# A change to a kernel

A Trainium2 kernel in raw Bass. Each change is traced through the code before it is run; then its result is given, and at the end why.

## The inputs

From the reference program:

~~~python
kernel_name = 'mk_recurrent_d1_jaxref_r8_135a6a'
_drawn_inputs = setup_inputs
def setup_inputs(seed: int=0):
    np.random.seed(seed)
    _w = jnp.asarray
    def _L0_attn_setup():
        import jax, jax.numpy as jnp
        import numpy as np
        NH = 16
        key = jax.random.key(seed)
        ks = jax.random.split(key, 5)
        B, T, D = (2, 256, 256)
        scale = 0.02
        return {'x': jax.random.normal(ks[0], (B, T, D), dtype=jnp.float32), 'Wq': jax.random.normal(ks[1], (D, D), dtype=jnp.float32) * scale, 'Wk': jax.random.normal(ks[2], (D, D), dtype=jnp.float32) * scale, 'Wv': jax.random.normal(ks[3], (D, D), dtype=jnp.float32) * scale, 'Wo': jax.random.normal(ks[4], (D, D), dtype=jnp.float32) * scale}
    _L0_attn_in = _L0_attn_setup()
    def _L0_ffn_setup():
        import jax, jax.numpy as jnp
        import numpy as np
        DIM = 256
        HID = 704
        ZERO_POINT = 128.0
        def _qlinear(x, wq, scale):
            W = (wq.astype(jnp.float32) - ZERO_POINT) * scale[:, None]
            return jnp.einsum('bsd,hd->bsh', x, W)
        key = jax.random.key(seed)
        ks = jax.random.split(key, 7)
        B, S = (4, 256)
        sg = jax.random.uniform(ks[1], (HID,)) * (0.02 / np.sqrt(DIM)) + 0.0001
        su = jax.random.uniform(ks[3], (HID,)) * (0.02 / np.sqrt(DIM)) + 0.0001
        sd = jax.random.uniform(ks[5], (DIM,)) * (0.02 / np.sqrt(HID)) + 0.0001
        return {'x': jax.random.normal(ks[0], (B, S, DIM), dtype=jnp.float32), 'wq_gate': jax.random.randint(ks[2], (HID, DIM), 0, 32, dtype=jnp.int32), 's_gate': sg, 'wq_up': jax.random.randint(ks[4], (HID, DIM), 0, 32, dtype=jnp.int32), 's_up': su, 'wq_down': jax.random.randint(ks[6], (DIM, HID), 0, 32, dtype=jnp.int32), 's_down': sd}
    _L0_ffn_in = _L0_ffn_setup()
    _d = {'L0_attn_x': _L0_attn_in['x'], 'L0_attn_Wq': _L0_attn_in['Wq'], 'L0_attn_Wk': _L0_attn_in['Wk'], 'L0_attn_Wv': _L0_attn_in['Wv'], 'L0_attn_Wo': _L0_attn_in['Wo'], 'L0_ffn_wq_gate': _L0_ffn_in['wq_gate'], 'L0_ffn_s_gate': _L0_ffn_in['s_gate'], 'L0_ffn_wq_up': _L0_ffn_in['wq_up'], 'L0_ffn_s_up': _L0_ffn_in['s_up'], 'L0_ffn_wq_down': _L0_ffn_in['wq_down'], 'L0_ffn_s_down': _L0_ffn_in['s_down']}
    _x0 = _d['L0_attn_x']
    _d['L0_attn_x'] = jax.random.normal(jax.random.fold_in(jax.random.key(seed), 1), (4, 512, 256), dtype=_x0.dtype)
    del _x0
    return _d
def setup_inputs(seed=0):
    import zlib
    import numpy as np
    out = dict(_drawn_inputs(seed))
    spreads = {}
    factors = {'L0_attn_Wq': 8.0,
     'L0_attn_Wk': 8.0,
     'L0_attn_Wv': 8.0,
     'L0_attn_Wo': 8.0,
     'L0_ffn_s_gate': 8.0,
     'L0_ffn_s_up': 8.0,
     'L0_ffn_s_down': 8.0}
    for name, (base, spread) in spreads.items():
        noise = np.random.default_rng([zlib.crc32(name.encode()), seed]).standard_normal(out[name].shape)
        drawn = base * np.exp(spread * noise) if base else spread * noise
        out[name] = jnp.asarray(drawn.astype(out[name].dtype))
    for name, factor in factors.items():
        out[name] = (out[name] * factor).astype(out[name].dtype)
    return out
~~~

## The kernel

This version passes the check below. Parts that the changes do not touch are left out, as marked.

~~~python
from contextlib import ExitStack
import concourse.bass as bass
from concourse import mybir
ALU = mybir.AluOpType
ACT = mybir.ActivationFunctionType
F32 = mybir.dt.float32
F32R = mybir.dt.float32r
BF16 = mybir.dt.bfloat16
I32 = mybir.dt.int32
P = 128
B, T, D = 4, 512, 256
NH, HD = 16, 16
HID = 704
KD = D // P
TT = T // P
HT = -(-HID // P)
HIDP = HT * P
GH = 4
NG = NH // GH
HH = NH // 2
UNITS = GH * TT
SLOTS = 10
RC = T // HD
ROWC = 3 * HD
# ... lines 25 to 28 left out
LOWEST = -3e38
MAGIC = float(0x5F3759DF)
NEWTON = 4
LN_STEPS = 2 * TT + 3 + 3 * NEWTON
# ... lines 33 to 39 stand in the diff
def slot_blocks(k):
    if k < GH:
# ... lines 42 to 48 left out
def build(nc, x, wqkvT, woT, wgT, wuT, wdT, sg, su, sd, out):
    with ExitStack() as ctx:
        def sb(name, shape, dt=F32):
            return ctx.enter_context(nc.sbuf_tensor(name, shape, dt))
        def sem(name):
            return ctx.enter_context(nc.semaphore(name))
        ps = ctx.enter_context(nc.psum_tensor("ps", [P, 8, 512], F32))
        qp = sb("qp", [P, NH, T], F32R)
        kp = sb("kp", [P, NH, T], F32R)
        pt = sb("pt", [P, SLOTS, T])
        vt = sb("vt", [P, TT, NH, HD + 1])
        xin = sb("xin", [P, TT, D])
        xh = sb("xh", [P, KD, T], F32R)
        xl = sb("xl", [P, KD, T], F32R)
        wh = sb("wh", [P, KD, 3 * D], F32R)
        wl = sb("wl", [P, KD, 3 * D], F32R)
# ... lines 65 to 68 left out
        wdh = sb("wdh", [P, HT, D], F32R)
        wdl = sb("wdl", [P, HT, D], F32R)
        hh = sb("hh", [P, HT, T], F32R)
        hl = sb("hl", [P, HT, T], F32R)
        xn = sb("xn", [P, TT, D])
        zbuf = sb("zbuf", [P, 3, T])
        zs = zbuf[:, 0, :]
        zc = zbuf[:, 1, :]
        lc = zbuf[:, 2, :]
        rl = sb("rl", [P, RC])
# ... lines 79 to 81 left out
        u = sb("u", [P, TT, D])
        fth = sb("fth", [P, D])
        tri = sb("tri", [P, T], BF16)
# ... lines 85 to 91 stand in the diff
        mv = sb("mv", [P, TT, 2])
        nw = sb("nw", [P, 4, TT])
        nwi = sb("nwi", [P, 2, TT], I32)
        sgt = sb("sgt", [P, 3, HT])
        hsg = sb("hsg", [P, HT])
        qk_dram = nc.dram_tensor("qk_scratch", [2, 2, HH, 2, HD, T], F32, kind="Internal").ap()
        z_dram = nc.dram_tensor("z_scratch", [NG, P, T], F32, kind="Internal").ap()
        rl_dram = nc.dram_tensor("rl_scratch", [2, HH, T], F32, kind="Internal").ap()
        zero_dram = nc.dram_tensor("zero_scratch", [2, HH, T], F32, kind="Internal").ap()
        x_loaded = sem("x_loaded")
# ... lines 102 to 108 stand in the diff
        l_loaded = [sem("l_loaded_a"), sem("l_loaded_b")]
        rl_stored = sem("rl_stored")
        z_loaded = [sem("z_loaded_a"), sem("z_loaded_b")]
        res_loaded, out_stored = sem("res_loaded"), sem("out_stored")
        consts, pool_step, gu_float, wd_float = map(sem, ("consts", "pool_step", "gu_float", "wd_float"))
        qp_zero, kp_zero, kp_ones, dve_const = map(sem, ("qp_zero", "kp_zero", "kp_ones", "dve_const"))
        hi_done, lo_done, sc_step = map(sem, ("hi_done", "lo_done", "sc_step"))
        ln_step, xn_done, xt_ready, xhi_done, xlo_done = map(
            sem, ("ln_step", "xn_done", "xt_ready", "xhi_done", "xlo_done"))
        qk_ready, qhi_done, qlo_done, v_ready, v_done = map(
            sem, ("qk_ready", "qhi_done", "qlo_done", "v_ready", "v_done"))
# ... lines 120 to 133 stand in the diff
        raw_o = flat[:, n_qkv:n_qkv + n_o]
        raw_gu = flat[:, n_qkv + n_o:n_qkv + n_o + n_gu]
# ... lines 136 to 141 stand in the diff
        @block.sync
        def _(sp):
            sp.dma_start(xin[:], x[0].rearrange("(i p) d -> p i d", p=P)).then_inc(x_loaded, 16)
# ... lines 145 to 152 left out
            sp.dma_start(sgt[:, 1, :], su).then_inc(sc_loaded, 16)
            sp.dma_start(sdb[:], sd.rearrange("(a d) -> a d", a=1).to_broadcast([P, D])).then_inc(sd_loaded, 16)
            sp.wait_ge(qp_zero, 1)
# ... lines 156 to 184 stand in the diff
                sp.wait_ge(rl_stored, 16 * (2 * b + half + 1))
                sp.dma_start(lc, rl_dram[half].rearrange("h (o n) -> h o n", o=1).to_broadcast([HH, HD, T])
                             ).then_inc(z_loaded[half], 16)
            def c_rows(b, g):
                sp.wait_ge(ct_copied, NG * b + g + 1)
                sp.dma_start(qp[ROWC:ROWC + 2, GH * g:GH * (g + 1), :].bitcast(F32),
                             ctr[:].bitcast(F32)).then_inc(c_loaded, 16)
            def store_out(b, p):
                sp.wait_ge(out_done, 2 * b + p + 1)
                sp.dma_start(out[b].rearrange("(i p) d -> p i d", p=P)[:, 2 * p:2 * p + 2, :],
# ... lines 195 to 201 stand in the diff
                    sp.dma_start(buf[again:again + HD, heads, :].bitcast(F32),
                                 qk_dram[w, half, :, 0].rearrange("h d n -> d h n")).then_inc(pack_loaded[half], 16)
# ... lines 204 to 236 stand in the diff
            sp.wait_ge(out_stored, 32 * B)
        @block.tensor
        def _(pe):
            def split3(dst, lh, ll, rh, rl, start, stop):
                nc.tensor.matmul(dst, lh, rh, start=start, stop=False)
                nc.tensor.matmul(dst, lh, rl, start=False, stop=False)
                return nc.tensor.matmul(dst, ll, rh, start=False, stop=stop)
# ... lines 244 to 271 stand in the diff
                        for k in range(KD):
                            rows = slice(i * P, (i + 1) * P)
                            dst = ps[:, ST0 + n, (i % 2) * D:(i % 2 + 1) * D]
                            last = split3(dst, xh[:, k, rows], xl[:, k, rows], wh[:, k, 2 * D:], wl[:, k, 2 * D:],
                                          k == 0, k == KD - 1)
                    last.then_inc(v_ready, 1)
            def gate_up(b, m, between=None):
                banks = (GA, GB) if m % 2 == 0 else (MI, BZ)
# ... lines 280 to 295 stand in the diff
                        if between and (w, k) != (1, 1):
                            between(2 * w + k)
                last.then_inc(gu_ready, 1)
                if between:
                    between(3)
            def maxima_slot(b, g, k):
                if k == 0 and g % 2 == 0:
                    pe.wait_ge(pack_loaded[g // 2], 16 * 5 * (b + 1))
# ... lines 304 to 322 stand in the diff
                                            kp[:, h, 0:w], start=True, stop=True)
# ... lines 324 to 336 stand in the diff
                        for k in range(2):
                            dst = ps[:, SM0 + n, (i % 2) * D:(i % 2 + 1) * D]
                            last = split3(dst, zh[:, k, rows], zl[:, k, rows], woh[:, k, :], wol[:, k, :],
                                          k == 0, k == 1)
                    last.then_inc(o_ready, 1)
# ... lines 342 to 357 left out
            def values(b, g, js, stage):
# ... lines 359 to 363 left out
                for j in js:
                    for a in range(GH):
                        k, c = SLOT_OF[a, j]
                        last = nc.tensor.matmul(ps[32 * a:32 * a + HD + 1, BZ, j * P:],
# ... lines 368 to 420 stand in the diff
            nc.scalar.copy(wh[:].rearrange("p k n -> p (k n)"), raw_qkv).then_inc(hi_done, 1)
            act_e.wait_ge(wo_loaded, 16)
            nc.scalar.copy(woh[:].rearrange("p k n -> p (k n)"), raw_o).then_inc(hi_done, 1)
            def split_gu_hi():
                for w in range(2):
                    act_e.wait_ge(gu_float, w + 1)
                    nc.scalar.copy(guh[:, w].rearrange("p k n -> p (k n)"),
                                   raw_gu[:, w * KD * HIDP:(w + 1) * KD * HIDP]).then_inc(hi_done, 1)
            def split_x(b):
                for k in range(KD):
                    act_e.wait_ge(xt_ready, KD * b + k + 1)
                    if k == 0 and not first(b):
# ... lines 433 to 474 stand in the diff
                if first(b):
                    act_e.wait_ge(wd_float, 1)
                    nc.scalar.copy(wdh[:].rearrange("p m n -> p (m n)"), raw_d).then_inc(hi_done, 1)
                    act_e.wait_ge(lo_done, 5)
                for g in range(NG):
                    for k in range(SLOTS):
                        act_e.wait_ge(st_ready, SLOTS * (NG * b + g) + k + 1)
                        if k in (0, 4, 8) and not (first(b) and g == 0):
# ... lines 483 to 502 stand in the diff
            pool.reg_mov(spare, 1)
            nc.gpsimd.memset(ident[:], 0.0).then_inc(pool_step, 1)
# ... lines 505 to 520 left out
            def split_z(b, half):
# ... lines 522 to 528 left out
                nc.gpsimd.tensor_tensor(zl[:, half, :], zc, zh[:, half, :].bitcast(F32),
# ... lines 530 to 537 stand in the diff
                    carry(pool, spare)
                    nc.gpsimd.tensor_scalar(hh[:, m, :], act[:, m % 2, :], 1.0, 1.0, ALU.mult, ALU.mult).then_inc(hhi_done, 1)
                    pool.wait_ge(hhi_done, HT * b + m + 1)
                    nc.gpsimd.tensor_tensor(hl[:, m, :], act[:, m % 2, :], hh[:, m, :].bitcast(F32),
                                            ALU.subtract).then_inc(hlo_done, 1)
                if first(b):
# ... lines 544 to 551 stand in the diff
                        step = (4, 3, 2)[k // GH]
                        diag = blocks[:, 0:4:step, :] if k >= GH else blocks[:, 0:1, :]
                        carry(pool, spare)
                        nc.gpsimd.affine_select(out=diag, in_=diag, compare_op=ALU.is_ge, fill=0.0, base=0,
# ... lines 556 to 570 stand in the diff
                s = [LN_STEPS * b]
                def step(ins, wait=True):
                    s[0] = s[0] + 1
                    ins.then_inc(ln_step, 1)
                    if wait:
# ... lines 576 to 582 stand in the diff
                for i in range(TT):
                    step(nc.vector.bn_aggr(mv[:, i, :], stats[:, i, :]), i == TT - 1)
# ... lines 585 to 595 left out
            def split_gu_lo():
                for w in range(2):
                    dve.wait_ge(hi_done, 3 + w)
                    nc.vector.tensor_tensor(gul[:, w].rearrange("p k n -> p (k n)"),
                                            raw_gu[:, w * KD * HIDP:(w + 1) * KD * HIDP],
                                            guh[:, w].rearrange("p k n -> p (k n)").bitcast(F32),
                                            ALU.subtract).then_inc(lo_done, 1)
            def invert_sums(b, half):
                if half or not first(b):
                    dve.wait_ge(zn_done, 2 * b + half)
                dve.wait_ge(l_loaded[half], 16 * (b + 1))
                nc.vector.reciprocal(rl[:], rl[:]).then_inc(rl_done, 1)
            def norm_z(b, half):
                dve.wait_ge(z_loaded[half], 48 * (b + 1))
                nc.vector.tensor_tensor(zc, zc, lc, ALU.mult).then_inc(zn_done, 1)
            def hidden(b, m):
                gbank, ubank = (GA, GB) if m % 2 == 0 else (MI, BZ)
                a = act[:, m % 2, :]
                n = HT * b + m + 1
                dve.wait_ge(tanh_done, n)
                nc.vector.scalar_tensor_tensor(a, a, 1.0, ps[:, gbank, :], ALU.add, ALU.mult).then_inc(gate_done, 1)
                dve.wait_ge(gate_done, n)
                nc.vector.scalar_tensor_tensor(a, ps[:, ubank, :], sgt[:, 2, m:m + 1], a,
                                               ALU.mult, ALU.mult).then_inc(h_done, 1)
# ... lines 620 to 631 left out
            def negate(b, g):
                n = NG * b + g + 1
# ... lines 634 to 648 stand in the diff
                    dve.wait_ge(o_ready, k)
# ... lines 650 to 656 left out
            def yield_wait(b, n):
                if n == 0:
                    if isinstance(b, int) and b == B - 1:
# ... lines 660 to 675 stand in the diff
                for k in range(KD):
# ... lines 677 to 726 stand in the diff
                                    ALU.subtract).then_inc(lo_done, 1)
            dve.wait_ge(hi_done, 2)
            nc.vector.tensor_tensor(wol[:].rearrange("p k n -> p (k n)"), raw_o,
                                    woh[:].rearrange("p k n -> p (k n)").bitcast(F32),
# ... lines 731 to 741 stand in the diff
def kernel(**inputs):
    import numpy as np
    import concourse.bacc as bacc
    from concourse.bass_utils import run_bass_kernel_spmd as run
# ... lines 746 to 752 stand in the diff
        "wuT": np.pad(a["ffn_wq_up"].T, ((0, 0), (0, pad))),
        "wdT": np.pad(a["ffn_wq_down"].T, ((0, pad), (0, 0))),
# ... lines 755 to 765 left out
~~~

## The check

Each version is built for the chip and then run in the instruction-level simulator with its race detector on. The run must end, and the outputs must be finite and agree with the reference within bounds. A version can fail by a data race, a semaphore race, a deadlock, NaN or inf, wrong values, a read of memory that it has not written, or a refusal by the build. The simulator fills memory that was never written with NaN and refuses most reads of bytes that still belong to an earlier tile. The race detector takes semaphore waits and drains, with what follows from them, as order. Queue order serves between TensorE's matmuls and transposes, except in the row-tile case below; on another engine it does not order a compute instruction's write after an earlier compute instruction's read, whatever the distance. It also counts as data races, when nothing orders them, two engines on one PSUM bank and 32-partition quadrant, reads included; two matmuls from different row tiles of one tiling mode into one bank and quadrant; and two Pool instructions in which different Q7 cores both read or both write the same 16 partitions, the cores being counted from each operand's start partition. A wait on an engine's compute instruction covers its earlier compute instructions. Most reads of SBUF or PSUM bytes last written under another tensor's name are refused, padding included.

## Change 1, to the kernel above

~~~diff
--- before.py
+++ after.py
@@ -33,7 +33,9 @@
 SM0, SM1, ST0, ST1, BZ, GA, GB, MI = range(8)
 MAX_RING = ((SM0, SM1, ST0, ST1), (SM0, SM1, GA))
 ST_RING = (GB, ST0, ST1)
-QK_BANKS = (MI, SM0, SM1, MI)
+QK_BANKS = (GA, SM0, GA, SM1)
+CT = slice(2 * P, 3 * P)
+TILE_SLOTS = {m: [divmod(4 * (m - 1) + q, SLOTS) for q in range(4)] for m in range(1, HT)}
 def max_bank(g, k):
     ring = MAX_RING[g // 2]
     return ring[(SLOTS * g + k) % 4] if g < 2 else ring[k % 3]
@@ -85,7 +87,6 @@
         ident = sb("ident", [P, P])
         sdb = sb("sdb", [P, D])
         cn = sb("cn", [P, P])
-        cr = sb("cr", [P, UNITS], F32R)
         ctr = sb("ctr", [32, P], F32R)
         mx = sb("mx", [P, UNITS])
         stats = sb("stats", [P, TT, 6])
@@ -102,7 +103,7 @@
         wqkv_loaded, wo_loaded, gu_loaded, wd_loaded = map(
             sem, ("wqkv_loaded", "wo_loaded", "gu_loaded", "wd_loaded"))
         sc_loaded, sd_loaded, zero_stored = map(sem, ("sc_loaded", "sd_loaded", "zero_stored"))
-        qk_stored = [sem("qk_stored_a"), sem("qk_stored_b")]
+        qk_stored = [sem(f"qk_stored_{c}") for c in range(4)]
         pack_loaded = [sem("pack_loaded_a"), sem("pack_loaded_b")]
         c_loaded = sem("c_loaded")
         z_stored = sem("z_stored")
@@ -120,14 +121,14 @@
         gu_ready, tanh_done, gate_done, h_done, hhi_done, hlo_done = map(
             sem, ("gu_ready", "tanh_done", "gate_done", "h_done", "hhi_done", "hlo_done"))
         f_ready, f_done, fth_done, u_done = map(sem, ("f_ready", "f_done", "fth_done", "u_done"))
-        sm_ready, max_done, cr_done, cn_done, ct_ready, ct_copied = map(
-            sem, ("sm_ready", "max_done", "cr_done", "cn_done", "ct_ready", "ct_copied"))
+        sm_ready, max_done, cn_done, ct_ready, ct_copied = map(
+            sem, ("sm_ready", "max_done", "cn_done", "ct_ready", "ct_copied"))
         st_ready, exp_done, mask_done, pv_done, z_copied = map(
             sem, ("st_ready", "exp_done", "mask_done", "pv_done", "z_copied"))
         rl_done, zn_done, zhi_done, o_ready, o_used, out_done = map(
             sem, ("rl_done", "zn_done", "zhi_done", "o_ready", "o_used", "out_done"))
         zlo_done = [sem("zlo_done_a"), sem("zlo_done_b")]
-        stage = [pt[:, 2 * c:2 * c + 2, :] for c in range(4)]
+        stage = [act[:], xn[:].rearrange("p i d -> p (i d)").rearrange("p (s n) -> p s n", s=2)] * 2
         flat = pt[:].rearrange("p s n -> p (s n)")
         n_qkv, n_o, n_gu = KD * 3 * D, KD * D, 2 * KD * HIDP
         raw_qkv = flat[:, 0:n_qkv]
@@ -136,6 +137,8 @@
         raw_d = zbuf[:].rearrange("p a n -> p (a n)")
         def first(b):
             return isinstance(b, int) and b == 0
+        def last(b):
+            return isinstance(b, int) and b == B - 1
         def carry(engine, register):
             engine.reg_alu(register, register, 1, ALU.bitwise_or)
         block = ctx.enter_context(nc.Block())
@@ -156,29 +159,30 @@
             sp.dma_start(zero_dram, qp[64:66, 0:HH, :].bitcast(F32)).then_inc(zero_stored, 16)
             sp.wait_ge(kp_zero, 1)
             sp.wait_ge(dve_const, 1)
-            sp.dma_start(kp[ROWC:ROWC + 2, :, :].bitcast(F32), act[0:HD, :, :]).then_inc(kp_ones, 16)
+            sp.dma_start(kp[ROWC:ROWC + 2, :, :].bitcast(F32), u[0:HD, :, :]).then_inc(kp_ones, 16)
             sp.dma_start(raw_d.bitcast(I32).rearrange("p (m n) -> p m n", m=HT),
                          wdT.rearrange("(m p) n -> p m n", p=P)).then_inc(wd_loaded, 16)
             sp.wait_ge(zero_stored, 16)
             sp.wait_ge(kp_ones, 16)
-            def z_trip(b, g):
-                half, part = g // 2, 64 * (g % 2)
+            def store_z(b, g):
                 sp.wait_ge(z_copied, NG * b + g + 1)
                 sp.dma_start(z_dram[g], zs).then_inc(z_stored, 16)
                 sp.wait_ge(z_stored, 16 * (NG * b + g + 1))
+            def load_z(b, g):
+                half, part = g // 2, 64 * (g % 2)
                 if g == 0 and not first(b):
                     sp.wait_ge(zlo_done[1], b)
                 if g == 2:
                     sp.wait_ge(zlo_done[0], b + 1)
                 rows = z_dram[g].rearrange("(a r) n -> a r n", a=GH)
                 sp.dma_start(zbuf[part:part + 64, 1, :], rows[:, 0:HD, :]).then_inc(z_loaded[half], 16)
-                if g % 2 == 1:
-                    if g == 3:
-                        sp.wait_ge(rl_stored, 16 * (2 * b + 1))
-                    elif not first(b):
-                        sp.wait_ge(rl_stored, 32 * b)
-                    sums = z_dram[g - 1:g + 1].rearrange("g (a r) (d c) -> (g a) r d c", a=GH, c=RC)
-                    sp.dma_start(rl[:], sums[:, HD, :, :]).then_inc(l_loaded[half], 16)
+            def load_sums(b, half):
+                if half == 1:
+                    sp.wait_ge(rl_stored, 16 * (2 * b + 1))
+                elif not first(b):
+                    sp.wait_ge(rl_stored, 32 * b)
+                sums = z_dram[2 * half:2 * half + 2].rearrange("g (a r) (d c) -> (g a) r d c", a=GH, c=RC)
+                sp.dma_start(rl[:], sums[:, HD, :, :]).then_inc(l_loaded[half], 16)
             def rl_trip(b, half):
                 sp.wait_ge(rl_done, 2 * b + half + 1)
                 sp.dma_start(rl_dram[half], rl[:]).then_inc(rl_stored, 16)
@@ -195,7 +199,10 @@
                              xin[:, 2 * p:2 * p + 2, :]).then_inc(out_stored, 16)
             def stack(b, half):
                 heads = slice(HH * half, HH * (half + 1))
-                sp.wait_ge(qk_stored[half], 64 * (b + 1))
+                if not first(b):
+                    sp.wait_ge(st_ready, NG * SLOTS * b - (0 if half else 2 * SLOTS))
+                for c in (2 * half, 2 * half + 1):
+                    sp.wait_ge(qk_stored[c], 32 * (b + 1))
                 for w, buf, both, again in ((0, qp, 0, 2 * HD), (1, kp, HD, 0)):
                     sp.dma_start(buf[both:both + 2 * HD, heads, :].bitcast(F32),
                                  qk_dram[w, half].rearrange("h s d n -> (s d) h n")).then_inc(pack_loaded[half], 16)
@@ -204,33 +211,46 @@
                 sp.dma_start(qp[ROWC:ROWC + 2, heads, :].bitcast(F32), zero_dram).then_inc(pack_loaded[half], 16)
             def batch(b):
                 if not first(b):
-                    sp.wait_ge(st_ready, NG * SLOTS * b)
-                stack(b, 0)
-                if not first(b):
-                    rl_trip(b - 1, 1)
+                    store_z(b - 1, 3)
+                    load_sums(b - 1, 1)
                 stack(b, 1)
                 if not first(b):
-                    sp.wait_ge(xn_done, TT * (b + 1))
-                    sp.dma_start(xin[:], x[b - 1].rearrange("(i p) d -> p i d", p=P)).then_inc(res_loaded, 16)
+                    load_z(b - 1, 2)
+                    load_z(b - 1, 3)
+                    rl_trip(b - 1, 1)
                 c_rows(b, 0)
-                if not first(b):
-                    store_out(b - 1, 0)
-                    store_out(b - 1, 1)
-                c_rows(b, 1)
                 if first(b):
                     sp.wait_ge(xn_done, TT)
                 else:
+                    store_out(b - 1, 0)
+                    store_out(b - 1, 1)
                     sp.wait_ge(out_stored, 32 * b)
-                sp.dma_start(xin[:], x[b + 1].rearrange("(i p) d -> p i d", p=P)).then_inc(x_loaded, 16)
-                for g in range(NG):
-                    if g + 2 < NG:
-                        c_rows(b, g + 2)
-                    if g == 2:
-                        rl_trip(b, 0)
-                    z_trip(b, g)
+                sp.dma_start(xin[:], x[B - 1 if last(b) else b + 1].rearrange("(i p) d -> p i d", p=P)
+                             ).then_inc(x_loaded, 16)
+                c_rows(b, 1)
+                c_rows(b, 2)
+                store_z(b, 0)
+                load_z(b, 0)
+                c_rows(b, 3)
+                store_z(b, 1)
+                load_z(b, 1)
+                load_sums(b, 0)
+                if not last(b):
+                    sp.wait_ge(xn_done, TT * (b + 2))
+                    sp.dma_start(xin[:], x[b].rearrange("(i p) d -> p i d", p=P)).then_inc(res_loaded, 16)
+                rl_trip(b, 0)
+                store_z(b, 2)
+                if not last(b):
+                    stack(b + 1, 0)
+            stack(0, 0)
             batch(0)
-            with sp.Fori(1, B) as b:
+            with sp.Fori(1, B - 1) as b:
                 batch(b)
+            batch(B - 1)
+            store_z(B - 1, 3)
+            load_sums(B - 1, 1)
+            load_z(B - 1, 2)
+            load_z(B - 1, 3)
             rl_trip(B - 1, 1)
             store_out(B - 1, 0)
             store_out(B - 1, 1)
@@ -244,28 +264,25 @@
             def transpose_x(b):
                 pe.wait_ge(xn_done, TT * (b + 1))
                 if not first(b):
-                    pe.wait_ge(ct_copied, NG * b)
+                    pe.wait_ge(max_done, NG * SLOTS * b)
                 for k in range(KD):
                     for i in range(TT):
                         last = nc.tensor.transpose(ps[:, SM0 + k, i * P:(i + 1) * P],
                                                    xn[:, i, k * P:(k + 1) * P], ident[:])
                     last.then_inc(xt_ready, 1)
-            def project_qk(b):
-                pe.wait_ge(xlo_done, KD * (b + 1))
-                if first(b):
-                    pe.wait_ge(hi_done, 1)
-                    pe.wait_ge(lo_done, 1)
-                for c, bank in enumerate(QK_BANKS):
-                    half, which = c // 2, c % 2
-                    if c == 0 and not first(b):
-                        pe.wait_ge(f_done, TT * b)
-                    if c == 3:
-                        pe.wait_ge(qlo_done, 4 * b + 1)
-                    col = which * D + half * P
-                    for k in range(KD):
-                        last = split3(ps[:, bank, :], wh[:, k, col:col + P], wl[:, k, col:col + P],
-                                      xh[:, k, :], xl[:, k, :], k == 0, k == KD - 1)
-                    last.then_inc(qk_ready, 1)
+            def project_qk(b, c):
+                if c == 0:
+                    pe.wait_ge(xlo_done, KD * (b + 1))
+                    if first(b):
+                        pe.wait_ge(hi_done, 1)
+                        pe.wait_ge(lo_done, 1)
+                if c == 2:
+                    pe.wait_ge(qlo_done, 4 * b + 1)
+                col = (c % 2) * D + (c // 2) * P
+                for k in range(KD):
+                    mm = split3(ps[:, QK_BANKS[c], :], wh[:, k, col:col + P], wl[:, k, col:col + P],
+                                xh[:, k, :], xl[:, k, :], k == 0, k == KD - 1)
+                mm.then_inc(qk_ready, 1)
             def project_v(b):
                 for n in range(2):
                     for i in (2 * n, 2 * n + 1):
@@ -280,16 +297,20 @@
                 if m == 0 and first(b):
                     pe.wait_ge(hi_done, 4)
                     pe.wait_ge(lo_done, 4)
-                if m == 0 and not first(b):
-                    pe.wait_ge(exp_done, NG * SLOTS * b)
-                if m == 1:
-                    pe.wait_ge(qlo_done, 4 * b + 4)
-                    if not first(b):
-                        pe.wait_ge(z_copied, NG * b)
+                if m == 0:
+                    pe.wait_ge(qlo_done, 4 * b + 3)
+                if m == 1 and not first(b):
+                    pe.wait_ge(f_done, TT * b)
                 if m >= 2:
                     pe.wait_ge(h_done, HT * b + m - 1)
                 cols = slice(m * P, (m + 1) * P)
                 for w in range(2):
+                    if w == 1 and m == 0 and not first(b):
+                        pe.wait_ge(exp_done, NG * SLOTS * b)
+                    if w == 1 and m == 1 and not first(b):
+                        pe.wait_ge(z_copied, NG * b)
+                    if w == 1 and m == HT - 1:
+                        pe.wait_ge(ct_copied, NG * b + 1)
                     for k in range(KD):
                         last = split3(ps[:, banks[w], :], guh[:, w, k, cols], gul[:, w, k, cols],
                                       xh[:, k, :], xl[:, k, :], k == 0, k == KD - 1)
@@ -304,19 +325,21 @@
                 if k == 0 and first(b) and g == 0:
                     pe.wait_ge(kp_ones, 16)
                 n = SLOTS * g + k
-                if g == 0 and k == 0:
-                    pe.wait_ge(qlo_done, 4 * b + 3)
+                if g == 0 and k == 1:
+                    pe.wait_ge(qlo_done, 4 * b + 4)
                 if g == 0 and k == 2:
                     pe.wait_ge(v_done, 2 * b + 2)
-                if g > 0 and k == 0:
-                    pe.wait_ge(ct_copied, NG * b + g)
-                if g == 1 and k == 2 and not first(b):
-                    pe.wait_ge(o_used, 2 * b)
+                if g == 1 and k in (6, 7) and not first(b):
+                    pe.wait_ge(o_used, 2 * (b - 1) + k - 5)
                 if g == 2 and k == 2:
                     pe.wait_ge(h_done, HT * b + 5)
                 depth = len(MAX_RING[g // 2])
-                if k >= depth:
+                if g < 2 and n >= depth:
                     pe.wait_ge(max_done, NG * SLOTS * b + n - depth + 1)
+                if g >= 2 and (g, k) != (2, 2):
+                    before = {0: (g - 1, 6 if g == 2 else 9), 1: (g - 1, 7 if g == 2 else 7), 2: (g - 1, 8)}
+                    pg, pk = before[k] if k < depth else (g, k - depth)
+                    pe.wait_ge(max_done, NG * SLOTS * b + SLOTS * pg + pk + 1)
                 for a, i, c in max_blocks(k):
                     h, w = GH * g + a, (i + 1) * P
                     last = nc.tensor.matmul(ps[:, max_bank(g, k), c:c + w], qp[:, h, i * P:(i + 1) * P],
@@ -324,13 +347,15 @@
                 last.then_inc(sm_ready, 1)
             def transpose_c(b, g):
                 pe.wait_ge(cn_done, 2 * (NG * b + g + 1))
-                nc.tensor.transpose(ps[:, SM0, 0:P], cn[:], ident[:]).then_inc(ct_ready, 1)
-            def project_out(b):
+                if g < 2:
+                    pe.wait_ge(h_done, HT * b + (4 if g == 0 else HT))
+                dst = ps[:, BZ, 0:P] if g == 0 else ps[:, MI, CT]
+                nc.tensor.transpose(dst, cn[:], ident[:]).then_inc(ct_ready, 1)
+            def project_out(b, over_maxima=True):
                 for half in range(2):
                     pe.wait_ge(zlo_done[half], b + 1)
-                pe.wait_ge(ct_copied, NG * (b + 1) + 1)
-                out_tiles()
-            def out_tiles():
+                if over_maxima:
+                    pe.wait_ge(max_done, NG * SLOTS * (b + 1) + 14)
                 for n in range(2):
                     for i in (2 * n, 2 * n + 1):
                         rows = slice(i * P, (i + 1) * P)
@@ -368,53 +393,63 @@
                                                 vt[:, j, GH * g + a, :], pt[:, k, c:c + T - j * P],
                                                 start=(j == 0), stop=(j == 2))
                 last.then_inc(pv_done, 1)
-            def project_down(b, i):
-                if i == 0:
+            def project_down(b, i, ms):
+                if ms[0] == 0 and i == 0:
                     pe.wait_ge(hlo_done, HT * (b + 1))
                     if first(b):
                         pe.wait_ge(hi_done, 5)
                         pe.wait_ge(lo_done, 5)
-                else:
+                elif ms[0] == 0:
                     pe.wait_ge(f_done, TT * b + i)
                 rows = slice(i * P, (i + 1) * P)
-                for m in range(HT):
-                    last = split3(ps[:, MI, 0:D], hh[:, m, rows], hl[:, m, rows], wdh[:, m, :], wdl[:, m, :],
-                                  m == 0, m == HT - 1)
-                last.then_inc(f_ready, 1)
+                for m in ms:
+                    mm = split3(ps[:, MI, 0:D], hh[:, m, rows], hl[:, m, rows], wdh[:, m, :], wdl[:, m, :],
+                                m == 0, m == HT - 1)
+                if ms[-1] == HT - 1:
+                    mm.then_inc(f_ready, 1)
             def batch(b):
-                project_qk(b)
-                gate_up(b, 0)
+                def last_values(q):
+                    if q == 0:
+                        values(b - 1, 3, (1, 3), 1)
+                    if q == 1:
+                        values(b - 1, 3, (2,), 2)
+                gate_up(b, 0, None if first(b) else last_values)
                 project_v(b)
-                gate_up(b, 1)
-                for g in (0, 1):
-                    for r in range(2):
-                        gate_up(b, 2 + 2 * g + r, lambda q: [
-                            maxima_slot(b, g, 5 * r + k) for k in ((0,), (1,), (2,), (3, 4))[q]])
-                    transpose_c(b, g)
-                    if g == 0 and not first(b):
-                        project_out(b - 1)
+                for m in range(1, HT):
+                    gate_up(b, m, lambda q: maxima_slot(b, *TILE_SLOTS[m][q]))
+                    if m == HT - 2:
+                        if not first(b):
+                            project_out(b - 1)
+                        transpose_c(b, 0)
                 for g in range(NG):
                     for k in range(SLOTS):
                         scores_slot(b, g, k)
                         if g + 2 < NG:
                             maxima_slot(b, g + 2, k)
-                        if k == 8:
-                            values(b, g, (0,), 0)
-                    if g + 2 < NG:
-                        transpose_c(b, g + 2)
-                    if g == NG - 1:
+                        if g and k == 1:
+                            values(b, g - 1, (1, 3), 1)
+                        if k == 3 and g + 1 < NG:
+                            transpose_c(b, g + 1)
+                        if k >= 4:
+                            project_down(b, g, (k - 4,))
+                        if g and k == 4:
+                            values(b, g - 1, (2,), 2)
+                        if not last(b) and g == 3 and k in (2, 4, 6, 8):
+                            project_qk(b + 1, k // 2 - 1)
+                    values(b, g, (0,), 0)
+                    if g == 2 and not last(b):
                         transpose_x(b + 1)
-                    values(b, g, (1, 3), 1)
-                    project_down(b, g)
-                    values(b, g, (2,), 2)
             pe.wait_ge(consts, 2)
             transpose_x(0)
+            for c in range(4):
+                project_qk(0, c)
             batch(0)
-            with pe.Fori(1, B) as b:
+            with pe.Fori(1, B - 1) as b:
                 batch(b)
-            for half in range(2):
-                pe.wait_ge(zlo_done[half], B)
-            out_tiles()
+            batch(B - 1)
+            values(B - 1, 3, (1, 3), 1)
+            values(B - 1, 3, (2,), 2)
+            project_out(B - 1, over_maxima=False)
         @block.scalar
         def _(act_e):
             act_e.wait_ge(wqkv_loaded, 16)
@@ -433,42 +468,59 @@
                         act_e.wait_ge(v_ready, 2 * b)
                         act_e.wait_ge(gu_ready, HT * b)
                     nc.scalar.copy(xh[:, k, :], ps[:, SM0 + k, :]).then_inc(xhi_done, 1)
+            def chunk_hi(b, c):
+                act_e.wait_ge(qk_ready, 4 * b + c + 1)
+                if c < 2 and not first(b):
+                    act_e.wait_ge(pack_loaded[0], 80 * b)
+                    act_e.wait_ge(pack_loaded[1], 80 * b)
+                if c == 0 and not first(b):
+                    act_e.wait_ge(hlo_done, HT * b)
+                if c == 1:
+                    act_e.wait_ge(xt_ready, KD * (b + 1))
+                if c >= 2:
+                    act_e.wait_ge(qk_stored[c - 2], 32 * (b + 1))
+                nc.scalar.copy(stage[c][:, 0, :].bitcast(F32R), ps[:, QK_BANKS[c], :]).then_inc(qhi_done, 1)
             def store_qk(b, c):
-                half, which = c // 2, c % 2
                 act_e.wait_ge(qlo_done, 4 * b + c + 1)
                 for s in range(2):
-                    act_e.dma_start(qk_dram[which, half, :, s],
-                                    stage[c][:, s, :]).then_inc(qk_stored[half], 16)
+                    act_e.dma_start(qk_dram[c % 2, c // 2, :, s], stage[c][:, s, :]).then_inc(qk_stored[c], 16)
+            def copy_c(b, g):
+                n = NG * b + g + 1
+                act_e.wait_ge(ct_ready, n)
+                if g or not first(b):
+                    act_e.wait_ge(c_loaded, 16 * (n - 1))
+                src = ps[0:32, BZ, 0:P] if g == 0 else ps[0:32, MI, CT]
+                nc.scalar.copy(ctr[:], src).then_inc(ct_copied, 1)
+            def copy_z(b, g):
+                act_e.wait_ge(pv_done, 3 * (NG * b + g + 1))
+                if g or not first(b):
+                    act_e.wait_ge(z_stored, 16 * (NG * b + g))
+                nc.scalar.copy(zs, ps[:, BZ, :]).then_inc(z_copied, 1)
+            def ffn_tanh(b, i):
+                act_e.wait_ge(f_done, TT * b + i + 1)
+                if i or not first(b):
+                    act_e.wait_ge(u_done, TT * b + i)
+                nc.scalar.activation(fth[:], u[:, i, :], ACT.Tanh, scale=0.5).then_inc(fth_done, 1)
             def batch(b):
-                for c, bank in enumerate(QK_BANKS):
-                    act_e.wait_ge(qk_ready, 4 * b + c + 1)
-                    if c == 0 and not first(b):
-                        act_e.wait_ge(pv_done, 3 * NG * b)
-                        act_e.wait_ge(pack_loaded[0], 80 * b)
-                        act_e.wait_ge(pack_loaded[1], 80 * b)
-                    if first(b) and c == 2:
-                        split_gu_hi()
-                    if first(b):
-                        act_e.wait_ge(lo_done, 2 if c < 2 else 4)
-                    nc.scalar.copy(stage[c][:, 0, :].bitcast(F32R), ps[:, bank, :]).then_inc(qhi_done, 1)
-                    if c:
-                        store_qk(b, c - 1)
-                store_qk(b, 3)
+                if not first(b):
+                    ffn_tanh(b - 1, TT - 1)
+                    copy_z(b - 1, NG - 1)
                 for m in range(HT):
                     if m == 1:
                         for n in range(2):
                             act_e.wait_ge(v_ready, 2 * b + n + 1)
-                            if n == 0 and not first(b):
-                                act_e.wait_ge(pv_done, 3 * NG * b)
                             nc.scalar.copy(vt[:, 2 * n:2 * n + 2, :, 0:HD],
                                            ps[:, ST0 + n, :].rearrange("p (i h d) -> p i h d", i=2, d=HD)
                                            ).then_inc(v_done, 1)
+                    if m == HT - 1:
+                        copy_c(b, 0)
                     act_e.wait_ge(gu_ready, HT * b + m + 1)
-                    if m >= 2 or not first(b):
+                    if m >= 2:
                         act_e.wait_ge(hlo_done, HT * b + m - 1)
+                    if m == 0:
+                        act_e.wait_ge(qk_stored[2], 32 * (b + 1))
                     if m == 0 and first(b):
                         act_e.wait_ge(sc_step, 1)
-                        act_e.wait_ge(kp_ones, 16)
                     gbank = GA if m % 2 == 0 else MI
                     nc.scalar.activation(act[:, m % 2, :], ps[:, gbank, :], ACT.Tanh,
                                          scale=hsg[:, m:m + 1]).then_inc(tanh_done, 1)
@@ -483,20 +535,35 @@
                             act_e.wait_ge(pv_done, 3 * (NG * b + g) - 2 + k // 4)
                         nc.scalar.activation(pt[:, k, :], ps[:, ST_RING[(SLOTS * g + k) % 3], :], ACT.Exp,
                                              scale=SCALE).then_inc(exp_done, 1)
-                    if g == NG - 1:
-                        split_x(b + 1)
-                    act_e.wait_ge(f_done, TT * b + g + 1)
-                    if g or not first(b):
-                        act_e.wait_ge(u_done, TT * b + g)
-                    nc.scalar.activation(fth[:], u[:, g, :], ACT.Tanh, scale=0.5).then_inc(fth_done, 1)
-                    act_e.wait_ge(pv_done, 3 * (NG * b + g + 1))
-                    if g or not first(b):
-                        act_e.wait_ge(z_stored, 16 * (NG * b + g))
-                    nc.scalar.copy(zs, ps[:, BZ, :]).then_inc(z_copied, 1)
+                        if k == 3 and g + 1 < NG:
+                            copy_c(b, g + 1)
+                        if k == 2 and g:
+                            ffn_tanh(b, g - 1)
+                        if k == 6 and g:
+                            copy_z(b, g - 1)
+                        if g == 3 and not last(b):
+                            if k == 0:
+                                split_x(b + 1)
+                            if k in (3, 5, 7, 9):
+                                chunk_hi(b + 1, (k - 3) // 2)
+                            if k in (5, 7, 9):
+                                store_qk(b + 1, (k - 5) // 2)
+                if not last(b):
+                    store_qk(b + 1, 3)
             split_x(0)
+            for c in range(4):
+                if c == 2:
+                    split_gu_hi()
+                chunk_hi(0, c)
+                if c:
+                    store_qk(0, c - 1)
+            store_qk(0, 3)
             batch(0)
-            with act_e.Fori(1, B) as b:
+            with act_e.Fori(1, B - 1) as b:
                 batch(b)
+            batch(B - 1)
+            ffn_tanh(B - 1, TT - 1)
+            copy_z(B - 1, NG - 1)
         @block.gpsimd
         def _(pool):
             spare = pool.alloc_register("pool_spare")
@@ -530,8 +597,8 @@
                                         ALU.subtract).then_inc(zlo_done[half], 1)
             def batch(b):
                 for m in range(HT):
-                    if m == 2 and not first(b):
-                        split_z(b - 1, 1)
+                    if m in (0, 4) and not first(b):
+                        split_z(b - 1, m // 4)
                     pool.wait_ge(h_done, HT * b + m + 1)
                     if m == 0 and not first(b):
                         pool.wait_ge(f_ready, TT * b)
@@ -544,8 +611,6 @@
                     pool.wait_ge(wd_loaded, 16)
                     nc.gpsimd.tensor_scalar(raw_d, raw_d.bitcast(I32), -ZERO_POINT, 1.0, ALU.add, ALU.mult).then_inc(wd_float, 1)
                 for g in range(NG):
-                    if g == 3:
-                        split_z(b, 0)
                     for k in range(SLOTS):
                         pool.wait_ge(exp_done, SLOTS * (NG * b + g) + k + 1)
                         blocks = pt[:, k, :].rearrange("p (a c) -> p a c", c=P)
@@ -556,15 +621,17 @@
                                                 pattern=[[0, diag.shape[1]], [1, P]],
                                                 channel_multiplier=-1).then_inc(mask_done, 1)
             batch(0)
-            with pool.Fori(1, B) as b:
+            with pool.Fori(1, B - 1) as b:
                 batch(b)
+            batch(B - 1)
+            split_z(B - 1, 0)
             split_z(B - 1, 1)
             pool.wait_ge(consts, spare)
         @block.vector
         def _(dve):
             spare = dve.alloc_register("dve_spare")
             dve.reg_mov(spare, 1)
-            nc.vector.memset(act[0:HD, :, :], 1.0).then_inc(dve_const, 1)
+            nc.vector.memset(u[0:HD, :, :], 1.0).then_inc(dve_const, 1)
             nc.vector.memset(vt[:, :, :, HD:HD + 1], 1.0).then_inc(dve_const, 1)
             nc.vector.memset(cn[:], 0.0).then_inc(dve_const, 1)
             def newton(b):
@@ -576,7 +643,7 @@
                         dve.wait_ge(ln_step, s[0])
                 dve.wait_ge(x_loaded, 16 * (b + 1))
                 if not first(b):
-                    dve.wait_ge(xt_ready, KD * b)
+                    dve.wait_ge(qk_stored[3], 32 * b)
                 for i in range(TT):
                     step(nc.vector.bn_stats(stats[:, i, :], xin[:, i, :]), i == TT - 1)
                 carry(dve, spare)
@@ -634,15 +701,10 @@
                 dve.wait_ge(max_done, SLOTS * n)
                 if g or not first(b):
                     dve.wait_ge(ct_ready, n - 1)
-                nc.vector.tensor_scalar(cr[:], mx[:], -1.0, None, ALU.mult).then_inc(cr_done, 1)
-                dve.wait_ge(cr_done, n)
-                nc.vector.tensor_copy(cn[:, 0:UNITS], cr[:].bitcast(F32)).then_inc(cn_done, 1)
-                nc.vector.scalar_tensor_tensor(cn[:, UNITS:2 * UNITS], mx[:], -1.0, cr[:].bitcast(F32),
+                nc.vector.tensor_scalar(cn[:, 0:UNITS].bitcast(F32R), mx[:], -1.0, None, ALU.mult).then_inc(cn_done, 1)
+                dve.wait_ge(cn_done, 2 * n - 1)
+                nc.vector.scalar_tensor_tensor(cn[:, UNITS:2 * UNITS], mx[:], -1.0, cn[:, 0:UNITS],
                                                ALU.mult, ALU.subtract).then_inc(cn_done, 1)
-                dve.wait_ge(ct_ready, n)
-                if g or not first(b):
-                    dve.wait_ge(c_loaded, 16 * (n - 1))
-                nc.vector.tensor_copy(ctr[:], ps[0:32, SM0, 0:P]).then_inc(ct_copied, 1)
             def finish(b):
                 for n in range(2):
                     k = 2 * b + n + 1
@@ -660,16 +722,17 @@
                         dve.wait_ge(x_loaded, 16 * (B + 1))
                     else:
                         dve.wait_ge(res_loaded, 16 * (b + 1))
-            def ffn_out(b, i):
-                n = TT * b + i + 1
-                dve.wait_ge(f_ready, n)
+            def scale_f(b, i):
+                dve.wait_ge(f_ready, TT * b + i + 1)
                 if i == 0:
                     if first(b):
                         dve.wait_ge(sd_loaded, 16)
+                        dve.wait_ge(kp_ones, 16)
                     else:
                         dve.wait_ge(out_done, 2 * b)
                 nc.vector.tensor_tensor(u[:, i, :], ps[:, MI, 0:D], sdb[:], ALU.mult).then_inc(f_done, 1)
-                dve.wait_ge(fth_done, n)
+            def gate_f(b, i):
+                dve.wait_ge(fth_done, TT * b + i + 1)
                 nc.vector.scalar_tensor_tensor(u[:, i, :], fth[:], 1.0, u[:, i, :],
                                                ALU.add, ALU.mult).then_inc(u_done, 1)
             def split_x(b):
@@ -677,50 +740,55 @@
                     dve.wait_ge(xhi_done, KD * b + k + 1)
                     nc.vector.tensor_tensor(xl[:, k, :], ps[:, SM0 + k, :], xh[:, k, :].bitcast(F32),
                                             ALU.subtract).then_inc(xlo_done, 1)
+            def chunk_lo(b, c):
+                dve.wait_ge(qhi_done, 4 * b + c + 1)
+                nc.vector.tensor_tensor(stage[c][:, 1, :].bitcast(F32R), ps[:, QK_BANKS[c], :], stage[c][:, 0, :],
+                                        ALU.subtract).then_inc(qlo_done, 1)
             def batch(b):
-                for c, bank in enumerate(QK_BANKS):
-                    if first(b) and c == 2:
-                        split_gu_lo()
-                    dve.wait_ge(qhi_done, 4 * b + c + 1)
-                    nc.vector.tensor_tensor(stage[c][:, 1, :].bitcast(F32R), ps[:, bank, :], stage[c][:, 0, :],
-                                            ALU.subtract).then_inc(qlo_done, 1)
-                if first(b):
-                    dve.wait_ge(sc_loaded, 32)
-                    nc.vector.tensor_scalar(hsg[:], sgt[:, 0, :], 0.5, None, ALU.mult).then_inc(sc_step, 1)
-                    dve.wait_ge(sc_step, 1)
-                    nc.vector.tensor_tensor(sgt[:, 2, :], hsg[:], sgt[:, 1, :], ALU.mult).then_inc(sc_step, 1)
-                    dve.wait_ge(sc_step, 2)
                 if not first(b):
-                    invert_sums(b - 1, 1)
+                    scale_f(b - 1, TT - 1)
+                    gate_f(b - 1, TT - 1)
+                    norm_z(b - 1, 0)
                 hidden(b, 0)
-                hidden(b, 1)
-                if not first(b):
-                    norm_z(b - 1, 1)
-                for g in (0, 1):
-                    for r in range(2):
-                        for k in range(5 * r, 5 * r + 5):
-                            maxima(b, g, k)
-                        hidden(b, 2 + 2 * g + r)
-                    negate(b, g)
-                    if g == 0 and not first(b):
-                        finish(b - 1)
+                for m in range(1, HT):
+                    for g, k in TILE_SLOTS[m]:
+                        maxima(b, g, k)
+                        if (g, k) == (0, SLOTS - 1):
+                            negate(b, 0)
+                    hidden(b, m)
+                    if not first(b):
+                        if m == 1:
+                            invert_sums(b - 1, 1)
+                        if m == 3:
+                            norm_z(b - 1, 1)
+                        if m == 4:
+                            finish(b - 1)
+                negate(b, 1)
                 if first(b):
                     dve.wait_ge(hi_done, 5)
                     nc.vector.tensor_tensor(wdl[:].rearrange("p m n -> p (m n)"), raw_d,
                                             wdh[:].rearrange("p m n -> p (m n)").bitcast(F32),
                                             ALU.subtract).then_inc(lo_done, 1)
                 for g in range(NG):
+                    for k in range(SLOTS):
+                        if g + 2 < NG:
+                            maxima(b, g + 2, k)
+                        if g and k == 0:
+                            scale_f(b, g - 1)
+                        if g and k == 3:
+                            gate_f(b, g - 1)
                     if g + 2 < NG:
-                        for k in range(SLOTS):
-                            maxima(b, g + 2, k)
                         negate(b, g + 2)
-                    if g == 2:
+                    if g == 2 and not last(b):
                         newton(b + 1)
-                        invert_sums(b, 0)
-                    if g == 3:
-                        norm_z(b, 0)
-                        split_x(b + 1)
-                    ffn_out(b, g)
+                if not last(b):
+                    split_x(b + 1)
+                    chunk_lo(b + 1, 0)
+                    chunk_lo(b + 1, 1)
+                    chunk_lo(b + 1, 2)
+                invert_sums(b, 0)
+                if not last(b):
+                    chunk_lo(b + 1, 3)
             dve.wait_ge(hi_done, 1)
             nc.vector.tensor_tensor(wl[:].rearrange("p k n -> p (k n)"), raw_qkv,
                                     wh[:].rearrange("p k n -> p (k n)").bitcast(F32),
@@ -731,11 +799,24 @@
                                     ALU.subtract).then_inc(lo_done, 1)
             newton(0)
             split_x(0)
+            for c in range(4):
+                if c == 2:
+                    split_gu_lo()
+                chunk_lo(0, c)
+            dve.wait_ge(sc_loaded, 32)
+            nc.vector.tensor_scalar(hsg[:], sgt[:, 0, :], 0.5, None, ALU.mult).then_inc(sc_step, 1)
+            dve.wait_ge(sc_step, 1)
+            nc.vector.tensor_tensor(sgt[:, 2, :], hsg[:], sgt[:, 1, :], ALU.mult).then_inc(sc_step, 1)
+            dve.wait_ge(sc_step, 2)
             dve.wait_ge(dve_const, 3)
             batch(0)
-            with dve.Fori(1, B) as b:
+            with dve.Fori(1, B - 1) as b:
                 batch(b)
             dve.wait_ge(consts, spare)
+            batch(B - 1)
+            scale_f(B - 1, TT - 1)
+            gate_f(B - 1, TT - 1)
+            norm_z(B - 1, 0)
             invert_sums(B - 1, 1)
             norm_z(B - 1, 1)
             finish(B - 1)
@@ -746,7 +827,7 @@
     a = {k.replace("L0_", ""): np.asarray(v) for k, v in inputs.items()}
     pad = HIDP - HID
     arrays = {
-        "x": np.ascontiguousarray(np.concatenate([a["attn_x"], a["attn_x"][B - 1:]])),
+        "x": a["attn_x"],
         "wqkvT": np.ascontiguousarray(np.concatenate([a["attn_Wq"], a["attn_Wk"], a["attn_Wv"]]).T),
         "woT": np.ascontiguousarray(a["attn_Wo"].T),
         "wgT": np.pad(a["ffn_wq_gate"].T, ((0, 0), (0, pad))),
~~~

### Trace

1. Hunks in order.
- Constants: `QK_BANKS` becomes GA, SM0, GA, SM1; `CT` is columns 256:384; `TILE_SLOTS` maps tiles 1..5 to maxima slots.
- Buffers: `cr` is dropped; `stage` becomes views of `act` and `xn`; `qk_stored` becomes four semaphores; `cr_done` goes; `last(b)` appears.
- SP: the ones come from `u`; `z_trip` splits into `store_z`, `load_z`, `load_sums`; `stack` moves ahead one batch; the last batch is peeled.
- PE: `project_qk` runs per chunk in g=3; `transpose_c` writes BZ or `MI, CT`; `project_down` is spread over k=4..9; values stages 1 and 2 move into the next g.
- ACT: `chunk_hi`, `copy_c`, `copy_z`, `ffn_tanh` interleave with the exps.
- Pool: `split_z` moves to m=0 and m=4.
- DVE: `negate` loses its copy; `ffn_out` splits into `scale_f` and `gate_f`; `chunk_lo` is placed at the batch end.
- Host: `x` has four batches.

2. Constants by hand: banks are SM0..MI = 0..7, so BZ=4, GA=5, GB=6, MI=7. HT=6, TT=4, SLOTS=10. `TILE_SLOTS[1]` is (0,0)..(0,3); `[3]` is (0,8),(0,9),(1,0),(1,1); `[5]` is (1,6)..(1,9). All 20 slots are covered once.

3. Does `xin` read past four batches? The index is `B - 1 if last(b) else b + 1`, at most 3. `x_loaded` counts 1 + 4 = 5 loads, matching `16 * (B + 1)` in the yield wait. `res_loaded` has one load per batch 0..2, matching `16 * (b + 1)`. The residual load waits `xn_done, TT * (b + 2)`, so `newton(b+1)` has finished with `xin`. Closed.

4. Staging in `act` and `xn`. Chunk 0 waits `hlo_done, HT * b`, so Pool is done with `act`. Chunk 1 waits `xt_ready`, so PE is done with `xn`. Chunks 2 and 3 wait `qk_stored[c - 2]` at 32(b+1), both stores of the earlier chunk. The next tanh waits `qk_stored[2]`, and `newton(b)` waits `qk_stored[3], 32 * b`. Each DMA semaphore is waited at its full total. The stores into `qk_dram` follow waits on both `pack_loaded` at 80b. Closed.

5. `stack(b, 0)` one batch early: it waits `st_ready` 40b-20, the end of scores g=0,1 of the earlier batch, and those are the heads it overwrites. `stack(b, 1)` waits 40b. Closed.

6. The z chain and possible deadlock. SP in batch b: `store_z` 0 and 1, `load_sums(b,0)`, the residual load, `rl_trip(b,0)`, `store_z(b,2)`. `rl_trip(b,0)` waits `rl_done` 2b+1, issued by DVE after `chunk_lo(b+1,2)`. That needs ACT at g=3 k=7, whose `copy_z(b,2)` at k=6 needs `z_stored` 16(4b+2), met by `store_z(b,1)`. There is no cycle. `z_loaded` has two loads plus one trip, 48 per batch. `load_z(b-1,2)` waits `zlo_done[0]` b, from Pool at m=0, after `norm_z(b-1,0)`, which is first on DVE. Closed.

7. `project_out` after tile 4: slots n=0..15 have been issued, the last users of SM0 and SM1 are n=12 and 13, and the wait is count 14. Slots (1,6) and (1,7), n=16 and 17, wait `o_used` +1 and +2. Closed.

8. `transpose_c(b,0)` into BZ: `h_done` 4 covers tile 3's up product, and tile 5 waits `ct_copied, NG * b + 1` before writing BZ. This use is guarded on both sides.

9. The other transposes go to `ps[:, MI, CT]`, bank 7, columns 256:384. The down projection writes `ps[:, MI, 0:D]`, bank 7, columns 0:256. Does the transpose clear an open group? It runs at k=3 and the group runs at k=4..9, so none is open. The accumulation bits are safe.

10. Is ACT's read of CT ordered before the next PE write of bank 7? Take b=0, g=0. PE at k=3 issues `transpose_c(0,1)`. At k=4 it issues scores slot 4, `maxima_slot(0,2,4)` and `project_down(0, 0, (0,))`. That last one takes the branch `ms[0] == 0 and i == 0` and waits `hlo_done` 6, `hi_done` 5 and `lo_done` 5. None is raised by ACT after `copy_c(0,1)`. ACT runs that copy after exp k=3: `act_e.wait_ge(ct_ready, 2)`, then it reads `ps[0:32, MI, CT]`.

11. Could an intervening wait cover it? The ring of three score banks asks for slot 4 only that exp of slot 1 is done, which precedes `copy_c`. `maxima_slot(0,2,4)` waits `max_done` for (2,1), a DVE event of maxima. The body of `scores_slot` is left out; its ring need is as above, and no printed PE line before k=4's product waits `ct_copied` 2 or `c_loaded` for group 1. The only printed `ct_copied` wait on PE is the one for group 0 in `gate_up`. `cn_done` for g=2 is a later tile's wait.

12. So PE writes partitions 0..127 of bank 7 while ACT may read partitions 0..31 of bank 7. The columns are disjoint, but the Trainium skill's PSUM page says that two engines on one bank and quadrant collide whatever the columns, and that the guard must be by bank and quadrant.

13. A second case of the same kind: `transpose_c(b,2)` at g=1, k=3. `negate(b,2)` ran at the end of DVE's g=0 loop, so `cn_done` is already up. `scale_f(b,0)` reads MI on DVE after `maxima(b,3,0)`. The PE wait before slot (3,3) is for (3,0)'s maximum, which precedes `scale_f`. ACT's `f_done` wait sits after exp k=2, whereas scores slot 3 needs only exp of slot 0. So DVE's read of MI and the transpose's write are unordered as well. `copy_c(b,2)` against `scale_f(b,0)` is ordered by `ffn_tanh` at k=2.

14. Remaining places. `kp_ones` reads `u[0:HD]`, written by the memset under that name, and `scale_f(0,0)` waits `kp_ones`. `cn[:, 0:UNITS]` is written through F32R, then read after `cn_done` 2n-1; the count is two per group, as `transpose_c` expects. The new ACT copy from PSUM to `ctr` is a legal operand pair, and it waits the earlier `c_loaded`. Chunk banks: GA is reused by chunk 2 only after `qlo_done` 4b+1, and tile 0 waits 4b+3.

15. Weighing: no printed line causes a deadlock or a refusal. The first fault met is in batch 0, g=0: `copy_c(0,1)` reading bank MI against `project_down(0,0,(0,))` writing it, with no `ct_copied` wait on PE. The race between `scale_f` and the transpose in g=1 follows. The forecast is a PSUM bank race; the residual doubt is an unseen wait in `scores_slot`.

Verdict before the run: it fails with a data race (chance of passing: 10 in 100).

### Result

The version failed with a data race.

~~~text
PsumBankConflict: PSUM bank conflict (core 0): Activation READ(ps) and the earlier PE WRITE(ps) both use PSUM bank 7, partitions 0-31, and nothing orders them: the earlier instruction is PE instruction #184 and engine Activation is only synchronized with PE instructions through #170.
Prior Instruction I-570 :  PE Matmult out=[dt.float32@ps_set+3584:[[4096, 128], [1, 256]]] in=[dt.float32r@wdh_set+256:[[1536, 128], [1, 256]], dt.float32r@hl_set+512:[[3072, 128], [1, 128]]] start_tensor_calc=False stop_tensor_calc=False tile_size=(128, 128) tile_position=(0, 0) 
Current Instruction I-2242 : ACT TensorCopy wait:S[c_loaded]>=16 out=[dt.float32r@ctr_set:[[128, 32], [1, 128]]] in=[dt.float32@ps_set+3840:[[4096, 32], [1, 128]]]  update:S[ct_copied]++1
~~~

## Trying a fix

Steps 10 to 12 found it: `copy_c(0, 1)` is the read of bank 7 with `c_loaded>=16`, and PE #184 is a down product of `project_down(0, 0, (1,))`, by `wdh_set+256`. Step 13 gives the reverse slip, `scale_f` against `transpose_c`; both get a PE wait.

~~~diff
--- before.py
+++ after.py
@@ -350,4 +350,6 @@
                 if g < 2:
                     pe.wait_ge(h_done, HT * b + (4 if g == 0 else HT))
+                else:
+                    pe.wait_ge(f_done, TT * b + g - 1)
                 dst = ps[:, BZ, 0:P] if g == 0 else ps[:, MI, CT]
                 nc.tensor.transpose(dst, cn[:], ident[:]).then_inc(ct_ready, 1)
@@ -402,4 +404,6 @@
                 elif ms[0] == 0:
                     pe.wait_ge(f_done, TT * b + i)
+                if ms[0] == 0 and i + 1 < NG:
+                    pe.wait_ge(ct_copied, NG * b + i + 2)
                 rows = slice(i * P, (i + 1) * P)
                 for m in ms:
~~~

`ct_copied` at `NG * b + i + 2` counts the copy made in the same group, and `f_done` at `TT * b + g - 1` counts the last `scale_f` before the transpose. Neither should deadlock: the copy needs PE only through k=3, and `scale_f` only the previous group's product and the maxima through k=0. The main risk is a second fault in the Fori batches or in left-out waits of `scores_slot` and `values`, since the first run ended in batch 0. Chance of passing: 75 in 100.

The patched version passed the check.

The pass confirms both waits together; neither was run alone, and the patched version was not run on a chip. The `ct_copied` wait cures the fault; the `f_done` wait rests on the code. Given up are the overlap of `copy_c` with the next down product and that of `scale_f` with the next transpose; nothing of the change goes. The forecast says `scale_f` needs "only" the product and the maxima, but `scale_f(b, 0)` also waits `sd_loaded` and `kp_ones`, or `out_done`.

## Why change 1 failed

The PSUM page's rule decides it: bank and quadrant count, not columns. Before the change the transpose went to SM0, and PE waited for `ct_copied` before the next group's maxima and before `project_out`.

A chip is exposed too: the PSUM page has a TensorE write against a ScalarE read raise `PSUM_COLLISION` and spoil data. Whether the two overlap in time here was not run.

The trace in hindsight. Steps 10 to 12 decided it with the right pair of operations. Step 10 names the product m=0 at k=4; the message names m=1 at k=5, under the same missing wait.

Step 1, "`stack` moves ahead one batch": only half 0 does; `stack(b, 1)` stays in `batch(b)`. Step 6, `norm_z(b-1,0)` "is first on DVE": it is third, after `scale_f` and `gate_f`, and the wait count stands.

Step 13's second race, `scale_f` against the transpose, follows from the printed lines, but no message shows it, and the waits left out of `scores_slot` and `values` could not be read. The patched version orders it: `pe.wait_ge(f_done, TT * b + g - 1)` is 1 for g=2 in batch 0.

Step 11 rested on the left-out body of `scores_slot`; the message settles that no wait there orders the pair.

To carry over. When a change moves a PSUM result into other columns of a bank that TensorE also fills, look for an order, by a wait on the TensorE queue or by a chain of waits, from the reading engine's completion to the next TensorE write to that bank and quadrant, and from the reader of the previous contents to the moved result's write as well.
